# A change to a kernel

A Trainium2 kernel in raw Bass. Each change is traced through the code before it is run; then its result is given, and at the end why.

## The inputs

From the reference program:

~~~python
kernel_name = 'mk_audio_tower_d1_tok_audfeat512_r4_ed8c6d'
~~~

The reference program's inputs, by name, type and shape:

~~~text
x: float32 [64, 375, 128]
L0_tok_W_in: float32 [4, 128, 128]
L0_tok_b_in: float32 [4, 128]
L0_tok_W_out: float32 [4, 128, 128]
L0_tok_b_out: float32 [4, 128]
L0_tok_core_diag: float32 [5, 128]
L0_attn_Q: float32 [8, 128, 128]
L0_attn_V: float32 [8, 128, 16]
L0_ffn_gate_w: float32 [8, 128]
L0_ffn_w1: float32 [8, 512, 128]
L0_ffn_w2: float32 [8, 128, 512]
L0_ffn_w3: float32 [8, 512, 128]
L0_ffn_sw1: float32 [512, 128]
L0_ffn_sw2: float32 [128, 512]
~~~

## The kernel

This version passes the check below. Parts that the changes do not touch are left out, as marked.

~~~python
from contextlib import ExitStack
import concourse.bass as bass
from concourse import mybir
F32 = mybir.dt.float32
BF16 = mybir.dt.bfloat16
I32 = mybir.dt.int32
U32 = mybir.dt.uint32
ALU = mybir.AluOpType
ACT = mybir.ActivationFunctionType
AX = mybir.AxisListType
D = 128
BATCH = 64
FRAMES = 374
TOK = FRAMES // 2
PAIRS = BATCH // 2
HALF = 192
COLS = 2 * HALF
RT = COLS // 128
M1 = TOK - 128
LAYERS = 4
HEADS = 8
STEPS = 12
SECOND = 2 * 192 - TOK
HD = 16
VW = 32
E = 8
INNER = 512
NC = INNER // 128
TOKENS = BATCH * TOK
CAP_TILES = -(-TOKENS // 128)
CAP = CAP_TILES * 128
TILES = (TOKENS + E * 127) // 128
ROWS = PAIRS * COLS
NO_ROW = 1 << 20
EPS = 1e-5
FIRST_FULL, LAST_FULL = 4, PAIRS - 4
BANKED = 4
LISTED = 8
SHARED_UP = ((PAIRS, 1), (PAIRS, 3), (PAIRS, 5), (PAIRS, 8), (PAIRS + 1, 1))
SHARED_DOWN = ((PAIRS, 4), (PAIRS, 7), (PAIRS, 11), (PAIRS + 1, 2))
ADDED = ((PAIRS, 6), (PAIRS, 8), (PAIRS + 1, 0), (PAIRS + 1, 4))
SLOTS = 2
XS = 4
FIRST_IDS = PAIRS - 12
def wait(eng, sem, count):
    if not (isinstance(count, int) and count <= 0):
        eng.wait_ge(sem, count)
def wait_apart(eng, sem, count, met):
    if not isinstance(count, int):
        count = eng.to_reg(count)
        eng.wait_ge(met, 1)
    wait(eng, sem, count)
def iterations(eng, step):
    for it in range(-2, FIRST_FULL):
        step(it, it % 2)
    turns = (LAST_FULL - FIRST_FULL + 1) // 2
    with eng.Fori(0, turns) as turn:
        step(turn * 2 + FIRST_FULL, FIRST_FULL % 2)
        step(turn * 2 + (FIRST_FULL + 1), (FIRST_FULL + 1) % 2)
    for it in range(FIRST_FULL + 2 * turns, PAIRS + 2):
        step(it, it % 2)
def tiles(eng, step, ready=None):
    for t in range(LISTED):
        step(t, t, 0)
    if ready:
        ready()
    with eng.Fori(1, TILES // LISTED - 1) as turn:
        for n in range(LISTED):
            step(turn * LISTED + n, n, turn)
    for t in range((TILES // LISTED - 1) * LISTED, TILES):
        step(t, t % LISTED, t // LISTED)
def has(tile):
    return not isinstance(tile, int) or 0 <= tile < TILES
def runs(pair):
    return not isinstance(pair, int) or 0 <= pair < PAIRS
def tower(nc, xT, w_in, b_in, w_out, b_out, core, q_w, v_w, gate_w, w1, w3, w2, sw1, sw2, out):
    ctx = ExitStack()
    with ctx:
        def sb(name, shape, dt=F32):
            return ctx.enter_context(nc.sbuf_tensor(name, shape, dt))
        def sem(name):
            return ctx.enter_context(nc.semaphore(name))
        w_in_sb = sb("w_in_sb", [128, LAYERS, D])
        w_out_sb = sb("w_out_sb", [128, LAYERS, D])
        w_out_c = sb("w_out_c", [128, LAYERS, D])
        b_in_sb = sb("b_in_sb", [128, LAYERS])
        b_out_sb = sb("b_out_sb", [128, LAYERS])
        core_sb = sb("core_sb", [128, LAYERS + 1])
        core_abs = sb("core_abs", [128, LAYERS + 1])
        q_sb = sb("q_sb", [128, HEADS, D])
        v_sb = sb("v_sb", [128, HEADS * HD])
        gate_sb = sb("gate_sb", [128, E])
        wide = sb("wide", [128, 2 * E * INNER])
        up_w = [sb(f"up_w{i}", [128, 2, INNER]) for i in range(SLOTS)]
        w2_sb = sb("w2_sb", [128, E * INNER])
        sw1_sb = sb("sw1_sb", [128, INNER])
        sw2_sb = sb("sw2_sb", [128, INNER])
        ident = sb("ident", [128, 128])
        before = sb("before", [128, 128], BF16)
        ones = sb("ones", [128, 128], BF16)
        minus_half = sb("minus_half", [128, RT])
        expert_no = sb("expert_no", [128, E])
        valid_hi = sb("valid_hi", [128, RT])
        valid = sb("valid", [128, RT])
        pad_far = sb("pad_far", [128, RT])
        xin = sb("xin", [128, 2, FRAMES])
        x_sq = sb("x_sq", [128, 2, FRAMES])
        xl = [sb(f"xl{i}", [128, 2, FRAMES]) for i in range(LAYERS)]
        sq = [sb(f"sq{i}", [128, 2, FRAMES]) for i in range(LAYERS)]
        z = [sb(f"z{i}", [128, 2, FRAMES]) for i in range(LAYERS + 1)]
        z_sum = sb("z_sum", [128, 2, FRAMES])
        pooled = sb("pooled", [128, COLS])
        h_raw = sb("h_raw", [128, RT, D])
        h_res = [sb(f"h_res{i}", [128, RT, D]) for i in range(2)]
        st1 = sb("st1", [128, RT, 6])
        mv1 = sb("mv1", [128, RT, 2])
        ve1 = sb("ve1", [128, RT])
        rstd1 = sb("rstd1", [128, RT])
        xn = sb("xn", [128, RT, D])
        xnT = [sb(f"xnT{i}", [128, COLS]) for i in range(2)]
        QX = HEADS * COLS
        qx = [wide[:, i * QX:i * QX + QX].rearrange("p (h b n) -> p h b n", h=HEADS // 2, b=2) for i in range(2)]
        xv = [sb(f"xv{i}", [128, 2, HEADS, VW]) for i in range(2)]
        xv_tail = [sb(f"xv_tail{i}", [128, 2, HEADS, VW]) for i in range(2)]
        neg_max = sb("neg_max", [128, 4, 2])
        prob = [wide[:, 2 * QX:2 * QX + 3 * COLS].rearrange("p (r n) -> p r n", r=3),
                sb("prob1", [128, 3, COLS])]
        w1_sb, w3_sb = wide[:, 0:E * INNER], wide[:, E * INNER:2 * E * INNER]
        pT0 = sb("pT0", [128, HEADS, 2, HALF])
        pT1 = sb("pT1", [128, HEADS, HALF])
        oT = sb("oT", [128, 2, COLS])
        rden = sb("rden", [128, RT * 4])
        attn = sb("attn", [128, RT * 4, HD])
        rows = sb("rows", [128, RT, 2 * D])
        st2 = sb("st2", [128, RT, 6])
        mv2 = sb("mv2", [128, RT, 2])
        ve2 = sb("ve2", [128, RT])
        rstd2 = sb("rstd2", [128, RT])
        xn2T_two = sb("xn2T", [128, 2, SECOND])
        xn2T = xn2T_two[:, :, :].rearrange("p b n -> p (b n)")[:, 0:COLS]
        logits = sb("logits", [128, RT, E])
        top = sb("top", [128, RT, 8])
        top_i = sb("top_i", [128, RT, 8], U32)
        top_f = sb("top_f", [128, RT])
        is_top = sb("is_top", [128, RT, E])
        chosen = sb("chosen", [128, RT, E], BF16)
        place = sb("place", [128, RT, E])
        place_of = sb("place_of", [128, RT, E])
        place_f = sb("place_f", [128, RT])
        place_i = sb("place_i", [128, RT], I32)
        next_place = sb("next_place", [128, E])
        ids_f = sb("ids_f", [128, RT])
        ids = sb("ids", [128, RT], I32)
        no_rows = sb("no_rows", [128, (E + 1) * CAP // 128], I32)
        count_i = sb("count_i", [1, E], I32)
        ntile_i = sb("ntile_i", [1, E], I32)
        ntile = sb("ntile", [1, E])
        zero8 = sb("zero8", [1, E])
        list_start = sb("list_start", [1, E])
        count = sb("count", [1, E])
        ends = sb("ends", [1, E])
        tile_no = sb("tile_no", [1, TILES])
        past = sb("past", [1, TILES, E])
        past_n = sb("past_n", [1, TILES, E])
        t_exp = sb("t_exp", [1, TILES])
        t_skip = sb("t_skip", [1, TILES])
        t_row = sb("t_row", [1, TILES])
        t_row2 = sb("t_row2", [1, TILES])
        tab_row = sb("tab_row", [1, TILES], I32)
        tab_w = sb("tab_w", [1, TILES], I32)
        tile_ids = [sb(f"tile_ids{i}", [128, 1], I32) for i in range(LISTED)]
        got = [z[i][:, :, :].rearrange("p a n -> p (a n)")[:, 0:2 * D] for i in range(BANKED)]
        xgT = [xn[:, i, :] for i in range(2)]
        res = [h_raw[:, i, :] for i in range(2)]
        half_tanh, gate_u, *hidT = (
            m[:, :, :].rearrange("p a n -> p (a n)")[:, 0:INNER] for m in sq)
        xs = [m[:, h, :] for m in (xin, x_sq) for h in range(2)]
        base = [m[:, :, :].rearrange("p a n -> p (a n)")[:, 0:COLS].rearrange("p (t n) -> p t n", t=RT)
                for m in (z[LAYERS], z_sum)]
        bank = [ctx.enter_context(nc.psum_tensor(f"bank{i}", [128, 512], F32)) for i in range(4)]
        score_ps = ctx.enter_context(nc.psum_tensor("score_ps", [128, 1024], F32))
        side_ps = ctx.enter_context(nc.psum_tensor("side_ps", [128, 1024], F32))
        pT0_ps, pT1_ps, pv_ps, d_ps = bank
        mix_ps, b_ps = side_ps[:, 0:512], side_ps[:, 512:1024]
        up_ps = (pT0_ps, pT1_ps, score_ps[:, 0:512], score_ps[:, 512:1024])
        y_ps = (d_ps, b_ps)
        sh_ps = (score_ps[:, 0:512], score_ps[:, 512:1024], mix_ps, b_ps)
        ysh_ps = (pT0_ps, pT1_ps)
        def shared_of(k, c):
            return xl[2 * (k % 2) + c // 2][:, c % 2, :]
        def store_base(eng, k):
            eng.wait_ge(s["base_ok"], k + 1)
            for t, lo, hi, at in token_pieces():
                eng.dma_start(row_store[k * COLS + at:k * COLS + at + hi - lo, D:2 * D], base[k % 2][lo:hi, t, :])\
                   .then_inc(base_out[k % 2], 16)
        def token_pieces():
            return ((0, 0, 128, 0), (1, 0, M1, 128), (1, M1, 128, HALF), (2, 0, FRAMES - 256, HALF + 128 - M1))
        def mix_bank(a, u):
            return pT0_ps if isinstance(a, int) and a < 2 and u % 2 else mix_ps
        def mix_free(a, u):
            return a * 16 + u - (1 if isinstance(a, int) and a < 2 and u > 0 else 0)
        def last_pair(c):
            return isinstance(c, int) and c == PAIRS - 1
        def scores_in(c, n):
            ps = side_ps if last_pair(c) and n % 4 >= 2 else score_ps
            at = 512 * (n % 2)
            return ps[:, at:at + 2 * TOK].rearrange("p (t n) -> p t n", t=2)
        def scores_free(c, n):
            return c * STEPS + n - (3 if last_pair(c) and n >= 4 else 1)
        def probs_T_bank(n):
            return pT0_ps if n % 2 == 0 else pT1_ps
        lists = nc.dram_tensor("lists", ((E + 1) * CAP, 1), I32, kind="Internal").ap()
        row_store = nc.dram_tensor("row_store", (ROWS, 2 * D), F32, kind="Internal").ap()
        xn2_store = nc.dram_tensor("xn2_store", (ROWS, D), F32, kind="Internal").ap()
        xn2T_store = nc.dram_tensor("xn2T_store", (PAIRS * 128, FRAMES), F32, kind="Internal").ap()
        s = {n: sem(n) for n in (
            "mixer_weights", "biases", "core_loaded", "attn_weights", "expert_weights", "shared_weights",
            "filled", "lists_cleared",
            "gp_const", "dve_const", "core_ready",
            "xin_loaded", "x_squared", "mix_mm", "mix_act", "z0_act", "squared", "z_added", "pooled_ok",
            "hT_tr", "h_out", "stat1", "mean1", "var1_eps", "rstd1_ok", "xn_ok", "xn_tr", "xnT_ok",
            "qx_mm", "qx_ok", "xv_mm", "xv_ok", "h_kept",
            "score_mm", "max_ok", "exp_ok", "pT_tr", "pTA_ok", "pTB_ok", "pv_mm", "oT_ok", "oT_tr",
            "rden_ok", "attn_ok", "h2_ok", "stat2", "mean2", "var2_eps", "rstd2_ok", "xn2_ok",
            "rows_stored", "xn2_tr", "xn2T_ok", "gate_mm", "logits_ok", "top_ok", "topi_ok", "topf_ok",
            "istop_ok", "chosen_ok", "rank_mm", "place_ok", "placeof_ok", "placef_ok", "placei_ok",
            "next_ok", "ids_stepped", "ids_ok", "scattered",
            "table_step", "table_ok",
            "xn2_stored", "xn2T_stored", "up_weights", "sh_mm", "gelu_ok", "ysh_mm", "base_ok", "w1_ok", "w3_ok",
            "up_mm", "x_tr", "xgT_ok", "tanh_ok", "gate_ok", "hid_ok",
            "down_mm", "res_ok")}
        ids_in = [sem(f"ids_in{i}") for i in range(LISTED)]
        xs_in = [sem(f"xs_in{i}") for i in range(XS)]
        base_in = [sem(f"base_in{i}") for i in range(2)]
        base_out = [sem(f"base_out{i}") for i in range(2)]
        got_in = [sem(f"got_in{i}") for i in range(BANKED)]
        base_got = [sem(f"base_got{i}") for i in range(BANKED)]
        stored = [sem(f"stored{i}") for i in range(2)]
        block = ctx.enter_context(nc.Block())
        @block.sync
        def _(sp):
            sp.dma_start(w_in_sb[:, :, :], w_in).then_inc(s["mixer_weights"], 16)
            sp.dma_start(xin[:, :, :], xT[:, 0:2 * FRAMES].rearrange("p (a n) -> p a n", a=2)).then_inc(s["xin_loaded"], 16)
            sp.dma_start(q_sb[:, :, :], q_w).then_inc(s["attn_weights"], 16)
            sp.dma_start(v_sb[:, :], v_w).then_inc(s["attn_weights"], 16)
            sp.dma_start(gate_sb[:, :], gate_w).then_inc(s["attn_weights"], 16)
            sp.dma_start(w2_sb[:, :], w2).then_inc(s["expert_weights"], 16)
            sp.dma_start(sw1_sb[:, :], sw1).then_inc(s["shared_weights"], 16)
            sp.dma_start(sw2_sb[:, :], sw2).then_inc(s["shared_weights"], 16)
            sp.wait_ge(s["filled"], 1)
            sp.dma_start(lists.rearrange("(p n) a -> p (n a)", p=128), no_rows[:, :]).then_inc(s["lists_cleared"], 16)
            def load_xs(k):
                if k >= XS:
                    sp.wait_ge(s["sh_mm"], (k - XS) * NC + NC)
                sp.dma_start(xs[k % XS], xn2T_store[k * 128:k * 128 + 128, :]).then_inc(xs_in[k % XS], 16)
            def load_ids(t, n, turn):
                wait(sp, stored[n % 2], ((turn - 1) * (LISTED // 2) + n // 2 + 1) * 16)
                place_t = sp.value_load(tab_row[0:1, bass.ds(t, 1)], min_val=0, max_val=(E + 1) * CAP_TILES - 1)
                sp.dma_start(tile_ids[n][:, :], lists[bass.ds(place_t * 128, 128), :]).then_inc(ids_in[n], 16)
            def load_base(k):
                if k >= 2:
                    sp.wait_ge(base_out[k % 2], k // 2 * 64)
                for t, lo, hi, at in token_pieces():
                    sp.dma_start(base[k % 2][lo:hi, t, :], row_store[k * COLS + at:k * COLS + at + hi - lo, D:2 * D])\
                      .then_inc(base_in[k % 2], 16)
            def step(it, par):
                a, d = it + 2, it - 1
                nxt = a + 1
                if runs(a) and (not isinstance(nxt, int) or nxt < PAIRS):
                    wait(sp, s["mix_mm"], a * 16 + 2)
                    wait(sp, s["x_squared"], a * 2 + 2)
                    src = xT[:, bass.ds(nxt * (2 * FRAMES), 2 * FRAMES)]
                    sp.dma_start(xin[:, :, :], src.rearrange("p (a n) -> p a n", a=2)).then_inc(s["xin_loaded"], 16)
                if isinstance(it, int) and it == PAIRS:
                    for k in range(2):
                        load_xs(k + XS)
                if runs(d):
                    wait(sp, s["xn2_ok"], d * RT + RT)
                    for t, lo, hi, at in ((0, 0, 128, 0), (1, 0, 64, 128), (1, 64, SECOND - 128, HALF + TOK),
                                          (1, SECOND - 128, 128, HALF), (2, 0, 128, 256 - SECOND + HALF)):
                        sp.dma_start(row_store[bass.ds(d * COLS + at, hi - lo), :], rows[lo:hi, t, :])\
                          .then_inc(s["rows_stored"], 16)
                        sp.dma_start(xn2_store[bass.ds(d * COLS + at, hi - lo), :], rows[lo:hi, t, 0:D])\
                          .then_inc(s["xn2_stored"], 16)
                    wait(sp, s["xn2T_ok"], d + 1)
                    sp.dma_start(xn2T_store[bass.ds(d * 128, 128), :].rearrange("p (b n) -> p b n", b=2),
                                 xn2T_two[:, :, 0:TOK]).then_inc(s["xn2T_stored"], 16)
                if isinstance(it, int) and it == PAIRS - 1:
                    sp.wait_ge(s["mix_mm"], PAIRS * 16)
                    sp.wait_ge(s["x_squared"], PAIRS * 2)
                    sp.wait_ge(s["z0_act"], PAIRS * 2)
                    sp.wait_ge(s["z_added"], PAIRS * 8)
                    sp.wait_ge(s["pooled_ok"], PAIRS * 2)
                    for k in range(XS):
                        load_xs(k)
                    for k in range(2):
                        load_base(k)
            iterations(sp, step)
            sp.wait_ge(s["score_mm"], PAIRS * STEPS)
            sp.wait_ge(s["pT_tr"], PAIRS * STEPS)
            for k in range(PAIRS):
                if 2 <= k < PAIRS - XS:
                    load_xs(k + XS)
                if k < 2 * E:
                    w_sb, w_up = (w1_sb, w1) if k % 2 == 0 else (w3_sb, w3)
                    part = slice(k // 2 * INNER, k // 2 * INNER + INNER)
                    sp.dma_start(w_sb[:, part], w_up[:, part]).then_inc(s["up_weights"], 16)
                if 1 <= k < PAIRS - 1:
                    load_base(k + 1)
                if k == FIRST_IDS:
                    sp.wait_ge(s["scattered"], 16 * PAIRS * RT)
                    sp.wait_ge(s["table_ok"], 4)
                if FIRST_IDS <= k < FIRST_IDS + LISTED:
                    load_ids(k - FIRST_IDS, k - FIRST_IDS, 0)
            store_base(sp, PAIRS - 1)
            def more_ids(t, n, turn):
                if has(t + LISTED):
                    load_ids(t + LISTED, n, turn + 1)
            tiles(sp, more_ids)
            for par in range(2):
                sp.wait_ge(stored[par], 16 * ((TILES + 1 - par) // 2))
        @block.gpsimd
        def _(gp):
            gp.memset(no_rows[:, :], NO_ROW).then_inc(s["filled"], 1)
            gp.memset(ident[:, :], 0.0).then_inc(s["gp_const"], 1)
            gp.memset(before[:, :], 1.0).then_inc(s["gp_const"], 1)
            gp.memset(valid[:, 0:2], 1.0)
            gp.memset(valid[:, 2:3], 0.0).then_inc(s["gp_const"], 1)
            gp.memset(valid_hi[:, 0:2], 0.0)
            gp.memset(valid_hi[:, 2:3], 1.0).then_inc(s["gp_const"], 1)
            gp.iota(ids_f[:, :], pattern=[[128, RT]], base=0, channel_multiplier=1,
                    allow_small_or_imprecise_dtypes=True)
            gp.iota(expert_no[:, :], pattern=[[1, E]], base=0, channel_multiplier=0,
                    allow_small_or_imprecise_dtypes=True)
            gp.iota(next_place[:, :], pattern=[[CAP, E]], base=0, channel_multiplier=0,
                    allow_small_or_imprecise_dtypes=True)
            gp.iota(list_start[:, :], pattern=[[CAP, E]], base=0, channel_multiplier=0,
                    allow_small_or_imprecise_dtypes=True)
            gp.iota(tile_no[:, :], pattern=[[1, TILES]], base=0, channel_multiplier=0,
                    allow_small_or_imprecise_dtypes=True).then_inc(s["gp_const"], 1)
            gp.wait_ge(s["gp_const"], 5)
            gp.affine_select(out=ident[:, :], in_=ident[:, :], compare_op=ALU.not_equal, fill=1.0,
                             base=0, pattern=[[-1, 128]], channel_multiplier=1).then_inc(s["gp_const"], 1)
            gp.affine_select(out=before[:, :], in_=before[:, :], compare_op=ALU.is_gt, fill=0.0,
                             base=0, pattern=[[1, 128]], channel_multiplier=-1).then_inc(s["gp_const"], 1)
            gp.affine_select(out=valid[:, 1:2], in_=valid[:, 1:2], compare_op=ALU.is_ge, fill=0.0,
                             base=M1 - 1, pattern=[[0, 1]], channel_multiplier=-1)
            gp.affine_select(out=valid_hi[:, 1:2], in_=valid_hi[:, 1:2], compare_op=ALU.is_gt, fill=1.0,
                             base=SECOND - 128, pattern=[[0, 1]], channel_multiplier=-1).then_inc(s["gp_const"], 1)
            gp.wait_ge(s["dve_const"], 4)
            def square(a, i, h):
                wait(gp, s["mix_act"], a * 16 + 4 * i + h + 1)
                gp.tensor_tensor(sq[i][:, h, :], xl[i][:, h, :], xl[i][:, h, :], ALU.mult).then_inc(s["squared"], 1)
            def step(it, par):
                a, b, d, e = it + 2, it + 1, it - 1, it - 2
                for n in range(STEPS):
                    i, m = divmod(n, 3)
                    if runs(a) and m == 0:
                        square(a, i, 0)
                    if n == 3 and runs(b):
                        wait_apart(gp, s["mean1"], b * RT + RT, s["filled"])
                        gp.tensor_scalar(ve1[:, :], mv1[:, :, 1], EPS, None, ALU.add).then_inc(s["var1_eps"], 1)
                        wait(gp, s["var1_eps"], b + 1)
                        gp.tensor_tensor(rstd1[:, :], ve1[:, :], minus_half[:, :], ALU.pow).then_inc(s["rstd1_ok"], 1)
                    if runs(a) and m == 0:
                        square(a, i, 1)
                    if runs(a) and n == 1:
                        wait(gp, s["xin_loaded"], a * 16 + 16)
                        wait(gp, s["z0_act"], a * 2)
                        for h in range(2):
                            gp.tensor_tensor(x_sq[:, h, :], xin[:, h, :], xin[:, h, :], ALU.mult)\
                              .then_inc(s["x_squared"], 1)
                    if n == 8 and runs(d):
                        wait_apart(gp, s["mean2"], d * RT + RT, s["filled"])
                        gp.tensor_scalar(ve2[:, :], mv2[:, :, 1], EPS, None, ALU.add).then_inc(s["var2_eps"], 1)
                        wait(gp, s["var2_eps"], d + 1)
                        gp.tensor_tensor(rstd2[:, :], ve2[:, :], minus_half[:, :], ALU.pow).then_inc(s["rstd2_ok"], 1)
                    if runs(a) and n in (5, 8, 9, 11):
                        k = (5, 8, 9, 11).index(n)
                        for h in range(2):
                            if k == 2:
                                wait(gp, s["z0_act"], a * 2 + h + 1)
                            else:
                                wait(gp, s["mix_act"], a * 16 + 4 * i + h + 3)
                            if k == 0:
                                wait(gp, s["pooled_ok"], a * 2 + h - 1)
                            else:
                                wait(gp, s["z_added"], a * 8 + 2 * (k - 1) + h + 1)
                            left = z[1] if k == 0 else z_sum
                            right = z[0] if k == 2 else z[i + 1]
                            gp.tensor_tensor(z_sum[:, h, :], left[:, h, :], right[:, h, :], ALU.add)\
                              .then_inc(s["z_added"], 1)
                    if n == 7 and runs(e):
                        wait_apart(gp, s["scattered"], e * RT * 16, s["filled"])
                        wait_apart(gp, s["ids_stepped"], e, s["filled"])
                        gp.tensor_copy(ids[:, :], ids_f[:, :]).then_inc(s["ids_ok"], 1)
                        wait_apart(gp, s["ids_ok"], e + 1, s["filled"])
                        gp.tensor_scalar(ids_f[:, :], ids_f[:, :], float(COLS), None, ALU.add).then_inc(s["ids_stepped"], 1)
                        wait_apart(gp, s["placei_ok"], e + 1, s["filled"])
                        if isinstance(e, int) and e == 0:
                            gp.wait_ge(s["lists_cleared"], 16)
                        for t in range(RT):
                            gp.indirect_dma_start(lists, bass.IndirectOffsetOnAxis(ap=place_i[:, t:t + 1], axis=0),
                                                  ids[:, t:t + 1], None, bounds_check=E * CAP - 1,
                                                  oob_is_err=False).then_inc(s["scattered"], 16)
            iterations(gp, step)
            gp.wait_ge(s["rows_stored"], 80 * PAIRS)
            def gather(t, n, turn):
                if not has(t):
                    return
                wait_apart(gp, ids_in[n % LISTED], (turn + 1 + n // LISTED) * 16, s["filled"])
                wait_apart(gp, s["res_ok"], t - BANKED + 1, s["filled"])
                gp.indirect_dma_start(got[n % BANKED][:, :], None, row_store,
                                      bass.IndirectOffsetOnAxis(ap=tile_ids[n % LISTED][:, :], axis=0),
                                      bounds_check=ROWS - 1, oob_is_err=False).then_inc(got_in[n % BANKED], 16)
            def scatter(t, n, turn):
                gather(t + BANKED, n + BANKED, turn)
                wait_apart(gp, s["res_ok"], t + 1, s["filled"])
                gp.indirect_dma_start(out, bass.IndirectOffsetOnAxis(ap=tile_ids[n][:, :], axis=0),
                                      res[n % 2][:, :], None, bounds_check=ROWS - 1,
                                      oob_is_err=False).then_inc(stored[n % 2], 16)
            def gather_first(t, src, cols, ready):
                gp.indirect_dma_start(got[t][:, cols], None, src,
                                      bass.IndirectOffsetOnAxis(ap=tile_ids[t][:, :], axis=0),
                                      bounds_check=ROWS - 1, oob_is_err=False).then_inc(ready, 16)
            gp.wait_ge(s["xn2_stored"], 80 * PAIRS)
            for t in range(BANKED):
                gp.wait_ge(ids_in[t], 16)
                gather_first(t, xn2_store, slice(0, D), got_in[t])
            for par in range(2):
                gp.wait_ge(base_out[par], PAIRS // 2 * 64)
            for t in range(BANKED):
                gp.wait_ge(s["x_tr"], t + 1)
                gather_first(t, row_store, slice(0, 2 * D), base_got[t])
            tiles(gp, scatter)
        @block.scalar
        def _(act):
            act.dma_start(core_sb[:, :], core).then_inc(s["core_loaded"], 16)
            act.dma_start(w_out_sb[:, :, :], w_out).then_inc(s["core_loaded"], 16)
            act.dma_start(b_in_sb[:, :], b_in).then_inc(s["biases"], 16)
            act.dma_start(b_out_sb[:, :], b_out).then_inc(s["biases"], 16)
            act.wait_ge(s["core_loaded"], 32)
            act.activation(core_abs[:, :], core_sb[:, :], ACT.Abs).then_inc(s["core_ready"], 1)
            act.wait_ge(s["core_ready"], 1)
            act.wait_ge(s["biases"], 32)
            def mixer_tanh(a, u):
                i, outer, h = u // 4, (u // 2) % 2, u % 2
                wait(act, s["mix_mm"], a * 16 + u + 1)
                if u == 2:
                    wait(act, s["z_added"], a * 8)
                dst = z[i + 1] if outer else xl[i]
                bias = b_out_sb if outer else b_in_sb
                act.activation(dst[:, h, :], mix_bank(a, u)[:, 0:FRAMES], ACT.Tanh, bias=bias[:, i:i + 1])\
                   .then_inc(s["mix_act"], 1)
            def step(it, par):
                a, b, c, d = it + 2, it + 1, it, it - 1
                for n in range(STEPS):
                    hp, m = divmod(n, 3)
                    q, two = (d, 3) if hp == 0 else (c, hp - 1)
                    if m == 1 and runs(q):
                        wait(act, s["pT_tr"], (q * 4 + two) * 3 + 2)
                        act.activation(pT0[:, 2 * two:2 * two + 2, 1, :],
                                       probs_T_bank(3 * two + 1)[:, 0:COLS].rearrange("p (h n) -> p h n", h=2),
                                       ACT.Copy).then_inc(s["pTB_ok"], 1)
                    if m == 2 and runs(q):
                        wait(act, s["pT_tr"], (q * 4 + two) * 3 + 3)
                        act.activation(pT1[:, 2 * two:2 * two + 2, :],
                                       probs_T_bank(3 * two + 2)[:, 0:COLS].rearrange("p (h n) -> p h n", h=2),
                                       ACT.Copy).then_inc(s["pTB_ok"], 1)
                    if runs(a) and m != 1:
                        mixer_tanh(a, 4 * hp + (0 if m == 0 else 3))
                    if n == 3 and runs(b):
                        wait(act, s["hT_tr"], b + 1)
                        wait(act, s["h_kept"], b)
                        act.activation(h_raw[:, :, :], b_ps[:, 0:COLS].rearrange("p (t n) -> p t n", t=RT), ACT.Copy,
                                       scale=1.0 / (2 * (LAYERS + 1))).then_inc(s["h_out"], 1)
                    if n == 6 and runs(b):
                        wait(act, s["xn_tr"], b + 1)
                        act.activation(xnT[1 - par][:, :], b_ps[:, 0:COLS], ACT.Copy).then_inc(s["xnT_ok"], 1)
                    if runs(c):
                        if m == 0:
                            wait(act, s["pT_tr"], (c * 4 + hp - 1) * 3)
                        wait(act, s["max_ok"], c * STEPS + n + 1)
                        for t in range(2):
                            row, half = (2, t) if m == 1 else (t, m // 2)
                            e = act.activation(prob[hp % 2][:, row, half * SECOND:half * SECOND + TOK],
                                               scores_in(c, n)[:, t, :], ACT.Exp, bias=neg_max[:, n % 4, t:t + 1])
                        e.then_inc(s["exp_ok"], 1)
                    if runs(a) and m != 2:
                        mixer_tanh(a, 4 * hp + 1 + m)
                    if runs(a) and n in (7, 8):
                        h = n - 7
                        wait(act, s["x_squared"], a * 2 + h + 1)
                        act.activation(z[0][:, h, :], x_sq[:, h, :], ACT.Tanh, scale=core_abs[:, 0:1])\
                           .then_inc(s["z0_act"], 1)
                    if n == 10 and runs(b):
                        wait(act, s["h_out"], b + 1)
                        wait(act, s["h2_ok"], (b - 1) * 2)
                        act.activation(h_res[1 - par][:, :, :], h_raw[:, :, :], ACT.Copy).then_inc(s["h_kept"], 1)
            iterations(act, step)
            for k in range(PAIRS):
                if k >= 2:
                    act.wait_ge(s["ysh_mm"], k - 1)
                for c in range(NC):
                    act.wait_ge(s["sh_mm"], k * NC + c + 1)
                    act.activation(shared_of(k, c), sh_ps[c][:, 0:FRAMES], ACT.Gelu).then_inc(s["gelu_ok"], 1)
                if 1 <= k < PAIRS - 1:
                    store_base(act, k - 1)
            act.wait_ge(s["up_weights"], 32 * E)
            act.wait_ge(s["table_ok"], 4)
            def up_copy(t, n):
                if has(t):
                    w = act.value_load(tab_w[0:1, bass.ds(t, 1)], min_val=0, max_val=(E - 1) * INNER)
                    wait(act, s["up_mm"], (t - SLOTS) * 2 + 2)
                    act.activation(up_w[n % SLOTS][:, 0, :], w1_sb[:, bass.ds(w, INNER)], ACT.Copy)\
                       .then_inc(s["w1_ok"], 1)
            def xgT_copy(t, n):
                if has(t):
                    wait(act, s["x_tr"], t + 1)
                    wait(act, s["up_mm"], (t - 2) * 2 + 2)
                    act.activation(xgT[n % 2][:, :], pv_ps[:, 0:128], ACT.Copy).then_inc(s["xgT_ok"], 1)
            def activate(t, n):
                if has(t):
                    wait(act, s["up_mm"], t * 2 + 1)
                    wait(act, s["gate_ok"], t)
                    act.activation(half_tanh[:, :], up_ps[n % 2][:, :], ACT.Tanh, scale=0.5).then_inc(s["tanh_ok"], 1)
            def step2(t, n, turn):
                up_copy(t + 2, n + 2)
                activate(t + 1, n + 1)
                xgT_copy(t + 2, n)
# ... lines 531 to 538 left out
        def _(dve):
# ... lines 540 to 567 left out
            def layernorm(src, st, mv, stat, mean, n):
                for t in range(RT):
                    dve.bn_stats(st[:, t, :], src[t]).then_inc(s[stat], 1)
                for t in range(RT):
                    wait_apart(dve, s[stat], n * RT + t + 1, s["gp_const"])
                    dve.bn_aggr(mv[:, t, :], st[:, t, :]).then_inc(s[mean], 1)
            def merge(pair, g, p):
# ... lines 575 to 583 left out
                if g == 0:
                    wait(dve, s["rows_stored"], pair * 80)
                dve.tensor_tensor(rows[:, :, D + 64 * g:D + 64 * g + 64],
                                  h_res[p][:, :, 64 * g:64 * g + 64],
                                  attn[:, :, :].rearrange("p (t h) v -> p t (h v)", t=RT),
                                  ALU.add).then_inc(s["h2_ok"], 1)
            def pool(b, h):
                wait(dve, s["z_added"], b * 8 + 6 + h + 1)
                if h == 0:
                    wait(dve, s["hT_tr"], b)
                pairs = z_sum[:, h, :].rearrange("p (n two) -> p n two", two=2)
                dve.tensor_tensor(pooled[:, h * SECOND:h * SECOND + TOK], pairs[:, :, 0], pairs[:, :, 1],
                                  ALU.add).then_inc(s["pooled_ok"], 1)
            def qx_copy(b, j, p):
                wait(dve, s["qx_mm"], b * 8 + j + 1)
                src = b_ps[:, 0:COLS].rearrange("p (b n) -> p b n", b=2)
                dve.tensor_copy(qx[p][:, j // 2, :, HALF * (j % 2):HALF * (j % 2) + HALF], src).then_inc(s["qx_ok"], 1)
            def weighted_copy(g):
                src = pv_ps[:, 0:COLS].rearrange("p (b n) -> p b n", b=2)
                dst = oT[:, g, :].rearrange("p (t n) -> p t n", t=RT)
                dve.tensor_copy(dst[:, 0::2, :], src[:, :, 0:128])
                dve.tensor_copy(dst[:, 1, :].rearrange("p (b n) -> p b n", b=2), src[:, :, 128:HALF])\
                   .then_inc(s["oT_ok"], 1)
# ... lines 607 to 642 left out
            def values_copy(c, p):
                wait(dve, s["xv_mm"], c + 1)
                heads = b_ps[:, 0:384].rearrange("p (c h v) -> p c h v", c=3, h=HEADS)
                dve.tensor_copy(xv[p][:, :, :, 0:HD], heads[:, 0::2, :, :])
                for half in range(2):
                    x = dve.tensor_copy(xv_tail[p][64 * half:64 * half + 64, half, :, 0:HD],
                                        heads[64 * half:64 * half + 64, 1, :, :])
                x.then_inc(s["xv_ok"], 1)
            def add_shared(k):
                y = ysh_ps[k % 2]
                dve.wait_ge(base_in[k % 2], (k // 2 + 1) * 64)
                dve.wait_ge(s["ysh_mm"], k + 1)
                dve.tensor_tensor(base[k % 2][:, 0:2, :], base[k % 2][:, 0:2, :],
                                  y[:, 0:256].rearrange("p (t n) -> p t n", t=2), ALU.add)
                dve.tensor_tensor(base[k % 2][0:FRAMES - 256, 2, :], base[k % 2][0:FRAMES - 256, 2, :],
                                  y[0:FRAMES - 256, 256:384], ALU.add).then_inc(s["base_ok"], 1)
            def step(it, par):
                b, c, d, e = it + 1, it, it - 1, it - 2
                for n in range(STEPS):
                    hp, m = divmod(n, 3)
                    q, two = (d, 3) if hp == 0 else (c, hp - 1)
                    if isinstance(it, int) and (it, n) in ADDED:
                        add_shared(ADDED.index((it, n)))
                    if m == 0 and runs(q):
                        wait(dve, s["pT_tr"], (q * 4 + two) * 3 + 1)
# ... lines 668 to 720 left out
                    if n == 11 and runs(d):
                        wait(dve, s["xn2_tr"], d + 1)
                        wait(dve, s["xn2T_stored"], d * 16)
                        dve.tensor_copy(xn2T[:, :], d_ps[:, 0:COLS]).then_inc(s["xn2T_ok"], 1)
            iterations(dve, step)
            n = 0
            def done(ins):
                nonlocal n
                n += 1
                ins.then_inc(s["table_step"], 1)
                dve.wait_ge(s["table_step"], n)
# ... lines 732 to 737 left out
            for lo, hi in ((0, LISTED), (LISTED, TILES)):
                def over_tiles(ap):
                    return ap.rearrange("p (o e) -> p o e", o=1).to_broadcast([1, hi - lo, E])
                part = slice(lo, hi)
                if lo == LISTED:
                    add_shared(len(ADDED))
                done(dve.tensor_tensor(past[:, part, :],
                                       tile_no[:, part].rearrange("p (t o) -> p t o", o=1).to_broadcast([1, hi - lo, E]),
# ... lines 746 to 753 left out
                dve.tensor_scalar(tab_w[:, part], t_exp[:, part], float(E - 1), float(INNER), ALU.min, ALU.mult)\
                   .then_inc(s["table_ok"], 1)
            for k in range(len(ADDED) + 1, PAIRS):
                add_shared(k)
            dve.wait_ge(s["up_weights"], 32 * E)
            def up_copy(t, n):
                if has(t):
                    w = dve.value_load(tab_w[0:1, bass.ds(t, 1)], min_val=0, max_val=(E - 1) * INNER)
                    wait(dve, s["up_mm"], (t - SLOTS) * 2 + 2)
                    dve.tensor_copy(up_w[n % SLOTS][:, 1, :], w3_sb[:, bass.ds(w, INNER)]).then_inc(s["w3_ok"], 1)
            def hidden(t, n):
                if not has(t):
                    return
                wait(dve, s["hid_ok"], t)
                wait(dve, s["tanh_ok"], t + 1)
                dve.scalar_tensor_tensor(gate_u[:, :], half_tanh[:, :], 1.0, up_ps[n % 2][:, :], ALU.add, ALU.mult)\
                   .then_inc(s["gate_ok"], 1)
                wait(dve, s["gate_ok"], t + 1)
                wait(dve, s["up_mm"], t * 2 + 2)
                wait(dve, s["down_mm"], t - 1)
                dve.scalar_tensor_tensor(hidT[n % 2][:, :], gate_u[:, :], 0.5, up_ps[2 + n % 2][:, :], ALU.mult, ALU.mult)\
                   .then_inc(s["hid_ok"], 1)
            def step2(t, n, turn):
                up_copy(t + 2, n + 2)
                hidden(t + 1, n + 1)
                wait(dve, stored[n % 2], (turn * (LISTED // 2) + n // 2) * 16)
                wait(dve, s["down_mm"], t + 1)
                if isinstance(t, int) and t < BANKED:
                    dve.wait_ge(base_got[t], 16)
                dve.tensor_tensor(res[n % 2][:, :], got[n % BANKED][:, D:2 * D], y_ps[n % 2][:, 0:D], ALU.add)\
                   .then_inc(s["res_ok"], 1)
# ... lines 785 to 789 left out
        def _(pe):
            pe.wait_ge(s["mixer_weights"], 16)
            def mixer(a, u):
                i, outer, h = u // 4, (u // 2) % 2, u % 2
                wait(pe, s["mix_act"], mix_free(a, u))
                if outer:
                    if isinstance(a, int) and a == 0 and u == 2:
                        pe.wait_ge(s["core_ready"], 2)
                    wait(pe, s["squared"], a * 8 + 2 * i + h + 1)
# ... lines 799 to 805 left out
            def three_transposes(dst, src, done):
                for t in range(RT):
                    tr = pe.transpose(dst(t), src(t), ident[:, :])
                tr.then_inc(done, 1)
            def pooled_T(b):
                wait(pe, s["pooled_ok"], b * 2 + 2)
                wait(pe, s["xv_ok"], b)
                if isinstance(b, int) and b == 0:
                    pe.wait_ge(s["gp_const"], 8)
                three_transposes(lambda t: b_ps[:, t * 128:t * 128 + 128],
                                 lambda t: pooled[:, t * 128:t * 128 + 128], s["hT_tr"])
            def normed_T(b):
                wait(pe, s["xn_ok"], b * RT + RT)
                three_transposes(lambda t: b_ps[:, t * 128:t * 128 + 128],
                                 lambda t: xn[:, t, :], s["xn_tr"])
            def queries(b, j, p):
                if j == 0:
                    wait(pe, s["xnT_ok"], b + 1)
                    if isinstance(b, int) and b == 0:
                        pe.wait_ge(s["attn_weights"], 48)
                else:
# ... lines 827 to 834 left out
            def values(c, p):
                wait(pe, s["qx_ok"], c * 8 + 8)
                for t in range(RT):
                    v = pe.matmul(b_ps[:, t * 128:t * 128 + 128], xnT[p][:, t * 128:t * 128 + 128], v_sb[:, :],
                                  start=True, stop=True)
                v.then_inc(s["xv_mm"], 1)
# ... lines 841 to 858 left out
            def main_T(q, hp, half):
                wait(pe, s["exp_ok"], q * STEPS + 3 * hp + 2 + half)
                wait(pe, s["pTB_ok"], (q * 4 + hp) * 2 + half - 1)
                probs_T(hp, half, 256 * half)
            def tails_T(q, hp):
                wait(pe, s["exp_ok"], q * STEPS + 3 * hp + 3)
                wait(pe, s["pTA_ok"], q * 4 + hp + 1)
                probs_T(hp, 2, 128)
            def probs_T(hp, turn, first):
                p = prob[hp % 2]
                dst = probs_T_bank(3 * hp + turn)[:, 0:COLS].rearrange("p (h n) -> p h n", h=2)
                for h in range(2):
                    pe.transpose(dst[:, h, 0:128], p[:, h, first:first + 128], ident[:, :])
                pe.transpose(dst[:, :, 128:HALF], p[:, 2, first:first + 128], ident[:, :]).then_inc(s["pT_tr"], 1)
# ... lines 873 to 888 left out
            def heads_T(q, g):
                wait(pe, s["oT_ok"], q * 2 + g + 1)
                three_transposes(lambda t: d_ps[:, t * 128:t * 128 + 128],
                                 lambda t: oT[:, g, t * 128:t * 128 + 128], s["oT_tr"])
            def rank(e):
                wait(pe, s["chosen_ok"], e + 1)
                wait(pe, s["attn_ok"], e * 2 + 3 if not isinstance(e, int) or e + 1 < PAIRS else e * 2 + 2)
                for t in range(RT):
                    for t2 in range(t):
# ... lines 898 to 905 left out
            def shared_up(k):
                if k == 0:
                    pe.wait_ge(s["shared_weights"], 32)
                    pe.wait_ge(s["exp_ok"], PAIRS * STEPS)
                pe.wait_ge(xs_in[k % XS], (k // XS + 1) * 16)
                for c in range(NC):
                    if k > 0:
                        pe.wait_ge(s["gelu_ok"], (k - 1) * NC + c + 1)
                    pe.matmul(sh_ps[c][:, 0:FRAMES], sw1_sb[:, c * 128:c * 128 + 128], xs[k % XS],
                              start=True, stop=True).then_inc(s["sh_mm"], 1)
            def shared_down(k):
# ... lines 917 to 930 left out
                m.then_inc(s["ysh_mm"], 1)
            def step(it, par):
                a, b, c, d, e = it + 2, it + 1, it, it - 1, it - 2
                for n in range(STEPS):
                    hp, m = divmod(n, 3)
                    q, two = (d, 3) if hp == 0 else (c, hp - 1)
                    if isinstance(it, int) and it >= PAIRS:
                        if (it, n) in SHARED_UP:
                            shared_up(SHARED_UP.index((it, n)))
                        if (it, n) in SHARED_DOWN:
                            shared_down(SHARED_DOWN.index((it, n)))
                    if m == 0 and runs(a):
                        mixer(a, 4 * hp)
# ... lines 944 to 990 left out
            iterations(pe, step)
            for k in range(len(SHARED_UP), PAIRS):
                if k < PAIRS:
                    shared_up(k)
                    shared_down(k - 1)
            def rows_T(t, n, turn):
                if has(t):
                    pe.wait_ge(got_in[n % BANKED], (turn * (LISTED // BANKED) + n // BANKED + 1) * 16)
                    wait(pe, s["xgT_ok"], t)
                    pe.transpose(pv_ps[:, 0:128], got[n % BANKED][:, 0:D], ident[:, :]).then_inc(s["x_tr"], 1)
            def up(t, n):
                if not has(t):
                    return
                wait(pe, s["xgT_ok"], t + 1)
                if isinstance(t, int) and t == 0:
                    pe.wait_ge(s["gelu_ok"], PAIRS * NC)
                    pe.wait_ge(s["base_ok"], PAIRS - 1)
                if isinstance(t, int) and t == 1:
                    pe.wait_ge(s["base_ok"], PAIRS)
                wait(pe, s["hid_ok"], t - 1)
# ... lines 1011 to 1017 left out
            def step2(t, n, turn):
                up(t + 1, n + 1)
                w = pe.value_load(tab_w[0:1, bass.ds(t, 1)], min_val=0, max_val=(E - 1) * INNER)
                rows_T(t + 2, n + 2, turn)
                wait(pe, s["res_ok"], t - 1)
                wait(pe, s["hid_ok"], t + 1)
                for c in range(NC):
                    m = pe.matmul(y_ps[n % 2][:, 0:D], hidT[n % 2][:, c * 128:c * 128 + 128],
                                  w2_sb[:, bass.ds(w + c * 128, 128)], start=(c == 0), stop=(c == NC - 1))
                m.then_inc(s["down_mm"], 1)
# ... lines 1028 to 1034 left out
def kernel(**inputs):
# ... lines 1036 to 1038 left out
    def lay(name, *order):
        return np.asarray(inputs[name]).transpose(order)
# ... lines 1041 to 1059 left out
    for name, a in arrays.items():
        a = np.ascontiguousarray(a)
        feed[f"in_{name}"] = a
        args.append(nc.dram_tensor(f"in_{name}", a.shape, mybir.dt.from_np(a.dtype), kind="ExternalInput").ap())
    args.append(nc.dram_tensor("out_rows", (ROWS, D), F32, kind="ExternalOutput").ap())
# ... lines 1065 to 1069 left out
~~~

## The check

Each version is built for the chip and then run in the instruction-level simulator with its race detector on. The run must end, and the outputs must be finite and agree with the reference within bounds. A version can fail by a data race, a semaphore race, a deadlock, NaN or inf, wrong values, a read of memory that it has not written, or a refusal by the build. The simulator fills memory that was never written with NaN and refuses most reads of bytes that still belong to an earlier tile.

## Change 1, to the kernel above

~~~diff
--- before.py
+++ after.py
@@ -36,9 +36,9 @@
 FIRST_FULL, LAST_FULL = 4, PAIRS - 4
 BANKED = 4
 LISTED = 8
-SHARED_UP = ((PAIRS, 1), (PAIRS, 3), (PAIRS, 5), (PAIRS, 8), (PAIRS + 1, 1))
-SHARED_DOWN = ((PAIRS, 4), (PAIRS, 7), (PAIRS, 11), (PAIRS + 1, 2))
-ADDED = ((PAIRS, 6), (PAIRS, 8), (PAIRS + 1, 0), (PAIRS + 1, 4))
+SHARED_UP = ((PAIRS, 0), (PAIRS, 4), (PAIRS, 6), (PAIRS, 8), (PAIRS, 11), (PAIRS + 1, 2))
+SHARED_DOWN = ((PAIRS, 4), (PAIRS, 7), (PAIRS, 9), (PAIRS + 1, 1))
+ADDED = ((PAIRS, 5), (PAIRS, 8), (PAIRS, 10), (PAIRS + 1, 3))
 SLOTS = 2
 XS = 4
 FIRST_IDS = PAIRS - 12
@@ -252,6 +252,7 @@
             def load_xs(k):
                 if k >= XS:
                     sp.wait_ge(s["sh_mm"], (k - XS) * NC + NC)
+                sp.wait_ge(s["xn2T_stored"], (k + 1) * 16)
                 sp.dma_start(xs[k % XS], xn2T_store[k * 128:k * 128 + 128, :]).then_inc(xs_in[k % XS], 16)
             def load_ids(t, n, turn):
                 wait(sp, stored[n % 2], ((turn - 1) * (LISTED // 2) + n // 2 + 1) * 16)
@@ -260,6 +261,7 @@
             def load_base(k):
                 if k >= 2:
                     sp.wait_ge(base_out[k % 2], k // 2 * 64)
+                sp.wait_ge(s["rows_stored"], (k + 1) * 80)
                 for t, lo, hi, at in token_pieces():
                     sp.dma_start(base[k % 2][lo:hi, t, :], row_store[k * COLS + at:k * COLS + at + hi - lo, D:2 * D])\
                       .then_inc(base_in[k % 2], 16)
@@ -285,7 +287,7 @@
                     wait(sp, s["xn2T_ok"], d + 1)
                     sp.dma_start(xn2T_store[bass.ds(d * 128, 128), :].rearrange("p (b n) -> p b n", b=2),
                                  xn2T_two[:, :, 0:TOK]).then_inc(s["xn2T_stored"], 16)
-                if isinstance(it, int) and it == PAIRS - 1:
+                if isinstance(it, int) and it == PAIRS - 2:
                     sp.wait_ge(s["mix_mm"], PAIRS * 16)
                     sp.wait_ge(s["x_squared"], PAIRS * 2)
                     sp.wait_ge(s["z0_act"], PAIRS * 2)
~~~

### Trace

1. The hunks, in order.
   - Constants: `SHARED_UP` goes from 5 to 6 entries. `SHARED_DOWN` stays at 4 with new places, and `ADDED` stays at 4 with its third entry moved from (33,0) to (32,10). They touch `sh_mm`, `ysh_mm`, `base_ok`, `sh_ps` and `ysh_ps`.
   - `load_xs`: adds a wait `xn2T_stored >= (k+1)*16`.
   - `load_base`: adds a wait `rows_stored >= (k+1)*80`.
   - SP prefetch block: moves from it=31 to it=30. It touches `xin`, `x_sq`, `z[4]` and `z_sum`.

2. Is it=30 a Python integer on SP? `turns` = (28-4+1)//2 = 12, so the Fori covers 4..27 and 28..33 are unrolled. The block is therefore emitted once.

3. Can the block's waits be met at it=30? The mixer for pair 31 runs at a=it+2=31, so it=29, which gives `mix_mm` 512, `x_squared` 64, `z0_act` 64 and `z_added` 256. The last `xin` reload is nxt=31 at it=28. The pooling of b=31 belongs to it=30. SP has already waited `xn2T_ok` 30, which DVE raises at (30,11). The call of `pool` is left out, but `hT_tr` for b=it+1 is consumed by ACT at n=3 of the same trip. The block then waits `pooled_ok` 64 explicitly, so `xin`, `x_sq`, `z[4]` and `z_sum` are free. This closes.

4. Are the new DMA-semaphore waits exact? The Trainium skill (DMA page) warns that increments of DMAs in flight on one semaphore can mix. Before `xn2T_ok` 30, DVE waited `xn2T_stored` 29*16, and SP waited that `xn2T_ok`, so counts 16..64 are already settled. For k=30, 496 was settled by DVE's wait for d=31. For k=31, 512 is the full total. `merge` waits `pair * 80`, which settles `rows_stored` in the same way, and 2560 is the full total. Both hold.

5. `shared_up(0)` at (32,0): it waits `exp_ok` 384, so the score banks have been read. `scores_of` and part of `step` are left out; ACT emits the last exp at (31,11) with only `max_ok` 384 and an earlier `pT_tr` count before it. No printed line makes that exp need PE's trip 32.

6. SP at it=32 issues `load_xs(4)` and `load_xs(5)`, waiting `sh_mm` 4 and 8. PE gives 8 at (32,4), after `gelu_ok` 1..4. ACT reaches its gelus once `pT_tr` for q=31 is complete, and the last of those transposes belong to n=1. `shared_up(5)` at (33,2) needs `xs_in[1]` 32, which `load_xs(5)` supplies. This part can advance.

7. Now DVE's `ADDED`. Index 0 at (32,5) waits `base_in[0]` 64 and index 1 at (32,8) waits `base_in[1]` 64. Both come from `for k in range(2): load_base(k)` at it=30.
   Index 2 at (32,10) calls `add_shared(2)`, whose first wait is `base_in[k % 2], (k // 2 + 1) * 64`, i.e. `base_in[0] >= 128`. Who brings the second 64? Only `load_base(2)`, issued in SP's loop after `iterations(sp, step)` at k=1.

8. Can SP reach that loop? Its trip it=32 has d=31 and waits `xn2T_ok` d+1 = 32. That increment is DVE's `dve.tensor_copy(xn2T[:, :], ...)` under `if n == 11 and runs(d)`, at (32,11). DVE executes in program order and is stopped at (32,10). So DVE waits for `base_in[0]` 128 from SP, while SP waits for `xn2T_ok` 32 from DVE. The circle closes whatever the timing. In the old table index 2 stood at (33,0), after (32,11), so the base kernel is consistent with this.

9. Does the count of downs matter too? PE's tail is `for k in range(len(SHARED_UP), PAIRS)` with `shared_up(k)` and `shared_down(k - 1)`. Before: ups 0..4, downs 0..3, then k=5 gives up 5 and down 4. Now ups 0..5, downs 0..3, then k=6 gives up 6 and down 5. `shared_down(4)` is never called there. `ysh_mm` would be one short of the 32 that `add_shared(31)` waits for, and `add_shared(4)` would read `ysh_ps[0]` without its own result. The call of `shared_down(31)` is not among the printed lines, but it sits outside the change and supplies only its own increment. This is a second fault, met later.

10. Weighing: the moved prefetch and the extra waits hold. The cycle of step 8 is certain and comes first: pair 4's wrong sum needs DVE past (32,10), which it cannot pass. The missing down would bring another hang at the end. The forecast is a deadlock, with DVE held at `base_in[0]` and SP at `xn2T_ok`.

Verdict before the run: it deadlocks (chance of passing: 2 in 100).

### Result

The version deadlocked.

~~~text
DeadlockException: Deadlock detected!
simulate(): machine quiescent with 17 timeline(s) still parked — deadlock:
  Core 0: DVE waits for SP, SP waits for DVE.
  The program has branches, so an instruction said to be still to come may never run.
  Core 0: DVE is stuck at I-6434 (EventSemaphore, just before kernel.py:657): base_in0 (Sem200) is 64 and must be >= 128. SP I-419 (DMACopy, kernel.py:266) would add 16, but comes 5 instructions after I-412, where SP is stuck; 59 more instructions would add to it.
  Core 0: SP is stuck at I-412 (DMACopy, kernel.py:288): xn2T_ok (Sem152) is 31 and must be >= 32. DVE I-6439 (TensorCopy, kernel.py:726) would add 1, but comes 4 instructions after I-6434, where DVE is stuck.
  Core 0: PL is stuck at I-2041 (RegisterMove, just before kernel.py:405): placei_ok (Sem164) is 31 and must be >= 32. DVE I-6472 (TensorTensor, kernel.py:643) would add 1, but comes 24 instructions after I-6434, where DVE is stuck.
  Core 0: PE is stuck at I-10391 (Matmult, kernel.py:990): xn2T_ok (Sem152) is 31 and must be >= 32. DVE I-6439 (TensorCopy, kernel.py:726) would add 1, but comes 4 instructions after I-6434, where DVE is stuck.
  Core 0: ACT is stuck at I-3675 (DMACopy, kernel.py:194): base_ok (Sem177) is 2 and must be >= 3. DVE I-6436 (TensorTensor, kernel.py:659) would add 1, but comes 2 instructions after I-6434, where DVE 
~~~

## Trying a fix

Step 8 found this cycle: DVE stands at 64 of 128 on `base_in0`, SP at 31 of 32 on `xn2T_ok`. Index 2 must follow (32,11). Step 9's omitted `shared_down(4)` is supplied before PE's tail, keeping six early ups.

~~~diff
--- before.py
+++ after.py
@@ -39,5 +39,5 @@
 SHARED_UP = ((PAIRS, 0), (PAIRS, 4), (PAIRS, 6), (PAIRS, 8), (PAIRS, 11), (PAIRS + 1, 2))
 SHARED_DOWN = ((PAIRS, 4), (PAIRS, 7), (PAIRS, 9), (PAIRS + 1, 1))
-ADDED = ((PAIRS, 5), (PAIRS, 8), (PAIRS, 10), (PAIRS + 1, 3))
+ADDED = ((PAIRS, 5), (PAIRS, 8), (PAIRS + 1, 0), (PAIRS + 1, 3))
 SLOTS = 2
 XS = 4
@@ -992,4 +992,5 @@
                         g.then_inc(s["gate_mm"], 1)
             iterations(pe, step)
+            shared_down(len(SHARED_DOWN))
             for k in range(len(SHARED_UP), PAIRS):
                 if k < PAIRS:
~~~

DVE now raises `xn2T_ok` to 32 before `add_shared(2)`, so SP can reach `load_base(2)`. The added call gives pair 4 its down before `shared_up(6)`, which restores `ysh_mm` to one increment per pair. `shared_up(5)` needs gelus of pair 4, which follow `base_ok` 3 from (33,0), so no new cycle appears. The left-out waits of `shared_down` and bank uses late in the trips remain the risk. Chance of passing: 86 in 100.

The patched version passed the check.

The pass confirms both edits together; neither was tested alone, and no chip ran the patched version. The patch cures the cycle and supplies the missing down, and gives up the third addition's place in trip 32. "Index 2 must follow (32,11)" is too strong: `load_base(2)` ahead of SP's wait for `xn2T_ok` would also break the cycle. One `ysh_mm` increment per pair rests partly on left-out lines.

## Why change 1 failed

The deciding rule comes from the code: each engine's stream is in order, and each of the two counts in the cycle is raised by one engine only. Before the change, index 2 at (33,0) protected these lines. The trace's second fault has its own rule: the tail starts its ups at `len(SHARED_UP)` and its downs one pair earlier, so every down before that has to be issued ahead of the tail, from the table or by a separate call as in the patch. A chip would hang as well, since the cycle does not depend on timing.

The trace in hindsight. The forecast was right. Step 8 decided it, with step 7's counts. Step 9's second fault stands by count, but the failing run stopped before it; the patched version supplies that call, and no run tested the fault alone. Steps 3 and 5 leaned partly on left-out lines. The result settles step 3's doubt, since SP got past the it=30 block to its trip 32 wait, and `base_ok` at 2 shows that the first two additions finished. Step 9's `shared_down(31)` also rested on unprinted lines; the pass agrees with it, since DVE's last addition waits for `ysh_mm` 32.

To carry over. When a consumer's step moves earlier in an unrolled pipeline, find the instruction that supplies its semaphore count and check that the supplier's engine does not first wait for something the consumer's engine issues later. When one schedule table grows, check the tail loop that starts from its length against the tables paired with it.
